# A change to a kernel

A Trainium2 kernel in Tile for eight cores. Each change is traced through the code before it is run; then its result is given, and at the end why.

## The reference

~~~python
import numpy as np
import jax
import jax.numpy as jnp
def _softmax(x, axis=-1):
    return jax.nn.softmax(x, axis=axis)
def _gelu(x):
    return jax.nn.gelu(x, approximate=True)
def _silu(x):
    return jax.nn.silu(x)
def _sigmoid(x):
    return jax.nn.sigmoid(x)
def _layernorm(x, axis=-1, eps=1e-05):
    m = jnp.mean(x, axis=axis, keepdims=True)
    v = jnp.var(x, axis=axis, keepdims=True)
    return (x - m) / jnp.sqrt(v + eps)
def _scatter_add(tgt, idx, src, axis=0):
    return tgt.at[idx].add(src)
def _segment_sum(src, seg, n):
    return jax.ops.segment_sum(src, seg, n)
kernel_name = 'mk_xattn_seq_d1_seqx_r4_473709'
def setup_float32(seed: int=0):
    np.random.seed(seed)
    _w = jnp.asarray
    def _rec_inputs():
        import jax
        import jax.numpy as jnp
        _rk = jax.random.key(0)
        x = -0.000125 + 0.9999 * jax.random.normal(jax.random.fold_in(_rk, 1), (2, 512, 512), jnp.float32)
        _lenS = 512 - jax.random.randint(jax.random.fold_in(_rk, 7), (2,), 0, max(1, 512 // 4) + 1, jnp.int32)
        _lenS2 = 1024 - jax.random.randint(jax.random.fold_in(_rk, 8), (2,), 0, max(1, 1024 // 4) + 1, jnp.int32)
        _ctx_1024P = jax.random.normal(jax.random.fold_in(_rk, 11), (2, 16, 256), jnp.float32)
        _ctx_1024c = jax.random.dirichlet(jax.random.fold_in(_rk, 511), 0.3 * jnp.ones((16,), jnp.float32), (2, 1024))
        _ctx_1024t = jnp.einsum('bsk,bkd->bsd', _ctx_1024c, _ctx_1024P)
        _ctx_1024t = _ctx_1024t * jax.lax.rsqrt(jnp.mean(jnp.square(_ctx_1024t)) + 1e-12) * 0.953939
        ctx_1024 = 4.13588e-05 + 0.999923 * (_ctx_1024t + 0.3 * jax.random.normal(jax.random.fold_in(_rk, 611), (2, 1024, 256), jnp.float32))
        return (x, ctx_1024)
    x, ctx_1024 = _rec_inputs()
    def _L0_xattn_setup():
        import jax, jax.numpy as jnp
        import numpy as np
        EPS = 1e-06
        def _rmsnorm(x, w):
            var = jnp.mean(jnp.square(x), axis=-1, keepdims=True)
            return x * jax.lax.rsqrt(var + EPS) * w
        key = jax.random.key(0)
        ks = jax.random.split(key, 6)
        B, N, M = (4, 1024, 512)
        d_model, memory_dim = (512, 256)
        hidden_states = jax.random.normal(ks[0], (B, N, d_model), dtype=jnp.float32)
        memory = jax.random.normal(ks[1], (B, M, memory_dim), dtype=jnp.float32)
        W_mem = jax.random.normal(ks[2], (d_model, memory_dim), dtype=jnp.float32) / np.sqrt(memory_dim)
        W_gate = jax.random.normal(ks[3], (d_model, 2 * d_model), dtype=jnp.float32) / np.sqrt(2 * d_model)
        b_gate = jax.random.normal(ks[4], (d_model,), dtype=jnp.float32) * 0.01
        norm_w = jnp.ones((d_model,), dtype=jnp.float32)
        return {'hidden_states': hidden_states, 'memory': memory, 'W_mem': W_mem, 'W_gate': W_gate, 'b_gate': b_gate, 'norm_w': norm_w}
    _L0_xattn_all = _L0_xattn_setup()
    _L0_xattn_in = {k: v for k, v in _L0_xattn_all.items() if k in ('W_mem', 'W_gate', 'b_gate', 'norm_w')}
    del _L0_xattn_all
    return {'x': x, 'ctx_1024': ctx_1024, 'L0_xattn_W_mem': _L0_xattn_in['W_mem'], 'L0_xattn_W_gate': _L0_xattn_in['W_gate'], 'L0_xattn_b_gate': _L0_xattn_in['b_gate'], 'L0_xattn_norm_w': _L0_xattn_in['norm_w']}
def reference_float32(x, ctx_1024, L0_xattn_W_mem, L0_xattn_W_gate, L0_xattn_b_gate, L0_xattn_norm_w):
    import jax
    import jax.numpy as jnp
    def _L0_xattn_ref(hidden_states, memory, W_mem, W_gate, b_gate, norm_w):
        import jax, jax.numpy as jnp
        import numpy as np
        EPS = 1e-06
        def _rmsnorm(x, w):
            var = jnp.mean(jnp.square(x), axis=-1, keepdims=True)
            return x * jax.lax.rsqrt(var + EPS) * w
        D = hidden_states.shape[-1]
        memory_proj = jnp.einsum('bme,de->bmd', memory, W_mem)
        scores = jnp.einsum('bnd,bmd->bnm', hidden_states, memory_proj) / jnp.sqrt(jnp.float32(D))
        attn = jax.nn.softmax(scores, axis=-1)
        memory_context = jnp.einsum('bnm,bmd->bnd', attn, memory_proj)
        gate_input = jnp.concatenate([hidden_states, memory_context], axis=-1)
        gate = jax.nn.sigmoid(jnp.einsum('bnf,df->bnd', gate_input, W_gate) + b_gate)
        fused = hidden_states + gate * memory_context
        return _rmsnorm(fused, norm_w)
    x = _L0_xattn_ref(x, ctx_1024, L0_xattn_W_mem, L0_xattn_W_gate, L0_xattn_b_gate, L0_xattn_norm_w)
    return x
_drawn_inputs = setup_float32
def setup_float32(seed=0):
    import zlib
    import numpy as np
    out = dict(_drawn_inputs(seed))
    spreads = {'L0_xattn_norm_w': (1.0, 0.2)}
    factors = {'L0_xattn_b_gate': 53.777}
    for name, (base, spread) in spreads.items():
        noise = np.random.default_rng([zlib.crc32(name.encode()), seed]).standard_normal(out[name].shape)
        drawn = base * np.exp(spread * noise) if base else spread * noise
        out[name] = jnp.asarray(drawn.astype(out[name].dtype))
    for name, factor in factors.items():
        out[name] = (out[name] * factor).astype(out[name].dtype)
    return out
def setup_inputs():
    return {k: jnp.asarray(v).astype(jnp.bfloat16) for k, v in setup_float32(0).items()}
def reference(**inputs):
    out = reference_float32(**{k: v.astype(jnp.float32) for k, v in inputs.items()})
    return jax.tree.map(lambda v: v.astype(jnp.bfloat16), out)
~~~

## The kernel

This version passes the check below.

~~~python
import math
import concourse.bass as bass
import concourse.tile as tile
from concourse import mybir
from concourse.kernels.custom_comms.operand import DstId, remote_transfer
from concourse.libnrt import (
    PhysicalAddress,
    get_dma_mask_from_physical,
    logical_to_physical_core_id,
)
BF = mybir.dt.bfloat16
F32 = mybir.dt.float32
ACTF = mybir.ActivationFunctionType
ALU = mybir.AluOpType
AX = mybir.AxisListType.X
ET = mybir.EngineType
P = 128
D = 512
E = 256
M = 1024
EPS = 1e-6
LANES = (7, 8)
SCALE = 1.0 / (D ** 0.5)
def input_shard_spec():
    return {
        "x": ("core_a", ("core_b", "hbm"), None),
        "ctx_1024": ("core_a", None, None),
        "L0_xattn_W_gate": (("core_b", "hbm"), None),
    }
def phys_of(arm, rank):
    base = arm.logical - arm.logical % 8 - 128 * (arm.logical // 128)
    return logical_to_physical_core_id(base + rank, arm.node_id_4, trn_type="TRN2")
def engines_of(mask):
    return [e for e in range(16) if mask >> e & 1]
def bits(engines):
    return sum(1 << e for e in engines)
def share(tc, cc, sem, src, dst):
    nc = tc.nc
    for arm in tc.SwitchCoreId([ET.Pool]):
        rank = arm.logical % 8
        me = arm.pa.phys
        masks = [get_dma_mask_from_physical(me, phys_of(arm, r)) for r in range(8)]
        taken, transfers = 0, []
        for r in range(rank - rank % 4, rank - rank % 4 + 4):
            if r == rank:
                continue
            use = bits(engines_of(masks[r] & ~taken)[:4])
            taken |= use
            pa = PhysicalAddress.from_phys(phys_of(arm, r))
            transfers.append(
                remote_transfer(
                    dst_ids=[DstId(rid=pa.rid, pnc=pa.pnc)], dma_engine_mask=use,
                    remote_sem=sem.sem, src=src, dst=dst[:, rank % 4],
                )
            )
        cc.remote_dma_fused(transfers)
        nc.gpsimd.tensor_copy(dst[:, rank % 4], src)
def kernel(tc, ins, outs):
    nc = tc.nc
    x_d = ins["x"][0]
    ctx_d = ins["ctx_1024"][0]
    wm_d = ins["L0_xattn_W_mem"]
    wg_d = ins["L0_xattn_W_gate"]
    b_d = ins["L0_xattn_b_gate"]
    nw_d = ins["L0_xattn_norm_w"]
    out_d = outs[0]
    with (
        tc.tile_pool(name="sb", bufs=1) as sb,
        tc.tile_pool(name="ps", bufs=1, space=bass.MemoryType.PSUM) as ps,
    ):
        x = sb.tile([P, D], BF, name="x")
        ctx = sb.tile([P, 8, E], BF, name="ctx")
        wm = sb.tile([P, 4, E], BF, name="wm")
        wg = sb.tile([P, 2 * D], BF, name="wg")
        bias = sb.tile([P, D], BF, name="bias")
        nw = sb.tile([P, D], BF, name="nw")
        ident = sb.tile([P, P], BF, name="ident")
        ones = sb.tile([P, P], BF, name="ones")
        junk = sb.tile([P, D], BF, name="junk")
        xT = sb.tile([P, 4, P], BF, name="xT")
        xwT = sb.tile([P, 2, P], BF, name="xwT")
        ctxT = sb.tile([P, 2, M], BF, name="ctxT")
        wmT = sb.tile([P, 2, D], BF, name="wmT")
        slabx = sb.tile([P, 4, P], BF, name="slabx")
        slabm = sb.tile([P, 2, P], BF, name="slabm")
        g2s = sb.tile([P, 4, P], BF, name="g2s")
        wallx = sb.tile([P, 4, 4, P], BF, name="wallx")
        wallm = sb.tile([P, 4, 2, P], BF, name="wallm")
        allf = sb.tile([P, 8, D], BF, name="allf")
        allr = sb.tile([P, 8], F32, name="allr")
        mx = sb.tile([P, 2], F32, name="mx")
        negm = sb.tile([P, 1], F32, name="negm")
        dm = sb.tile([P, 1], F32, name="dm")
        euler = sb.tile([P, 1], F32, name="euler")
        fa = sb.tile([P, 1], F32, name="fa")
        ex = sb.tile([P, M], BF, name="ex")
        expT = sb.tile([P, 8, P], BF, name="expT")
        s2 = sb.tile([P, 3], F32, name="s2")
        s1 = sb.tile([P, 2], F32, name="s1")
        rs = sb.tile([P, 1], BF, name="rs")
        dfa = sb.tile([P, P], BF, name="dfa")
        cas = sb.tile([P, E], BF, name="cas")
        rbs = sb.tile([P, P], F32, name="rbs")
        cT = sb.tile([P, 2, P], BF, name="cT")
        th = sb.tile([P, D], BF, name="th")
        t1 = sb.tile([P, D], BF, name="t1s")
        f = sb.tile([P, D], BF, name="f")
        seen = sb.tile([P, 1], BF, name="seen")
        fw = sb.tile([P, D], BF, name="fw")
        sq = sb.tile([P, D], BF, name="sq")
        ss = sb.tile([P, 1], F32, name="ss")
        v = sb.tile([P, 2], F32, name="v")
        rstd = sb.tile([P, 1], F32, name="rstd")
        o = sb.tile([P, E], BF, name="o")
        on = sb.tile([P, 8, D], BF, name="on")
        collective = tc.collective(
            replica_groups=[list(range(8))], shared_outs=[wallx[:], wallm[:], allf[:], allr[:]],
            sems=6,
        )
        with collective as cc, tc.manual_schedule():
            sem_x, sem_m = cc.sems[0:2]
            sem_f = (cc.sems[2:4], cc.sems[4:6])
            nc.sync.dma_start(out=x[:], in_=x_d[:, :])
            nc.sync.dma_start(out=wg[:, 0:D], in_=wg_d[:, 0:D])
            ctx_r = ctx_d[:, :].rearrange("(p c) e -> p c e", c=8)
            wm_r = wm_d[:, :].rearrange("(c p) e -> p c e", p=P)
            pairs = [slice(2 * q, 2 * q + 2) for q in range(4)]
            nc.sync.dma_start(out=ctx[:, pairs[0], :], in_=ctx_r[:, pairs[0], :])
            nc.sync.dma_start(out=ctx[:, pairs[1], :], in_=ctx_r[:, pairs[1], :])
            nc.sync.dma_start(out=wm[:, pairs[0], :], in_=wm_r[:, pairs[0], :])
            nc.sync.dma_start(out=wm[:, pairs[1], :], in_=wm_r[:, pairs[1], :])
            nc.sync.dma_start(out=ctx[:, pairs[2], :], in_=ctx_r[:, pairs[2], :])
            nc.sync.dma_start(out=ctx[:, pairs[3], :], in_=ctx_r[:, pairs[3], :])
            nc.sync.dma_start(out=wg[:, D : 2 * D], in_=wg_d[:, D : 2 * D])
            nc.sync.dma_start(out=nw[:], in_=nw_d[:].unsqueeze(0).to_broadcast([P, D]))
            nc.vector.memset(ones[:], 1.0)
            nc.vector.memset(junk[:], 0.0)
            nc.vector.memset(euler[:], math.e)
            nc.gpsimd.affine_select(
                out=ident[:], in_=ones[:], compare_op=ALU.is_equal, fill=0.0, base=0,
                pattern=[[-1, P]], channel_multiplier=1,
            )
            nc.gpsimd.memset(bias[:], 0.0)
            nc.gpsimd.dma_start(out=bias[0:1, :], in_=b_d[:].unsqueeze(0))
            nc.scalar.preload_act_table(ACTF.Exp)
            warm = ps.tile([P, D], F32, name="warm", tag="g", bufs=1)
            for i in range(13):
                nc.tensor.matmul(
                    warm[:, 0:P], junk[:, 0:P], junk[:, 0:P], start=True, stop=True
                )
            t = ps.tile([P, 4, P], BF, name="t0", tag="tr", bufs=2)
            for c in range(4):
                nc.tensor.transpose(t[:, c, :], x[:, c * P : (c + 1) * P], ident[:])
            nc.vector.tensor_copy(xT[:], t[:])
            def slab_turn(half, dst, tag):
                tw = ps.tile([P, 4, P], BF, name="tw", tag=tag, bufs=2 if tag == "tr" else 1)
                for c in range(4):
                    nc.tensor.transpose(
                        tw[:, c, :], wg[:, (4 * half + c) * P : (4 * half + c + 1) * P], ident[:]
                    )
                nc.scalar.copy(dst, tw[:])
            slab_turn(0, slabx[:], "sl")
            share(tc, cc, sem_x, slabx[:], wallx[:])
            def turn(q):
                tag = ("tr", "tr", "sl", "tr")[q]
                t = ps.tile([P, 2, 2, P], BF, name="t1", tag=tag, bufs=2 if tag == "tr" else 1)
                for eb in range(2):
                    for c in range(2):
                        nc.tensor.transpose(
                            t[:, eb, c, :], ctx[:, q * 2 + c, eb * P : (eb + 1) * P], ident[:]
                        )
                copy = nc.scalar.copy if q == 2 else nc.vector.tensor_copy
                copy(ctxT[:, :, q * E : (q + 1) * E], t[:].rearrange("p b c n -> p b (c n)"))
            turn(0)
            turn(1)
            xw = [
                ps.tile([P, P], F32, name="xw0", tag="misc", bufs=1),
                ps.tile([P, P], F32, name="xw1", tag="mc", bufs=1),
            ]
            for d2 in range(2):
                for eb in range(2):
                    for dc in (2 * d2, 2 * d2 + 1):
                        nc.tensor.matmul(
                            xw[eb][:], wm[:, dc, eb * P : (eb + 1) * P], xT[:, dc, :],
                            start=dc == 0, stop=dc == 3,
                        )
            nc.vector.tensor_scalar_mul(xwT[:, 0, :], xw[0][:], SCALE)
            nc.scalar.mul(xwT[:, 1, :], xw[1][:], SCALE)
            turn(2)
            turn(3)
            sc = [
                ps.tile([P, 512], F32, name="sc0", tag="sc0", bufs=1),
                ps.tile([P, 512], F32, name="sc1", tag="sc1", bufs=1),
            ]
            def scores(h, lo, hi):
                for eb in range(2):
                    nc.tensor.matmul(
                        sc[h][:, lo:hi], xwT[:, eb, :], ctxT[:, eb, h * 512 + lo : h * 512 + hi],
                        start=eb == 0, stop=eb == 1,
                    )
            scores(0, 0, 512)
            nc.vector.tensor_reduce(mx[:, 0:1], sc[0][:], axis=AX, op=ALU.max, negate=True)
            slab_turn(1, g2s[:], "tr")
            scores(1, 0, 256)
            scores(1, 256, 512)
            nc.vector.tensor_reduce(mx[:, 1:2], sc[1][:], axis=AX, op=ALU.max, negate=True)
            nc.vector.tensor_tensor(negm[:], mx[:, 0:1], mx[:, 1:2], op=ALU.min)
            nc.scalar.activation(
                ex[:, 0:512], sc[0][:], ACTF.Exp, bias=mx[:, 0:1], accum_out=s2[:, 0:1]
            )
            nc.gpsimd.tensor_tensor(dm[:], negm[:], mx[:, 0:1], op=ALU.subtract)
            nc.gpsimd.tensor_tensor(fa[:], euler[:], dm[:], op=ALU.pow)
            for k in range(2):
                nc.scalar.activation(
                    ex[:, 512 + k * E : 512 + (k + 1) * E], sc[1][:, k * E : (k + 1) * E],
                    ACTF.Exp, bias=negm[:], accum_out=s2[:, 1 + k : 2 + k],
                )
            g = [
                ps.tile([P, E], F32, name="g0", tag="g", bufs=1),
                ps.tile([P, E], F32, name="g1", tag="misc", bufs=1),
            ]
            for h in range(2):
                nc.tensor.matmul(
                    g[h][:], ones[:], bias[:, h * E : (h + 1) * E], start=True, stop=False
                )
            def turn_w(eb):
                tm = ps.tile([P, 4, P], BF, name="tm", tag="sl", bufs=1)
                for c in range(4):
                    nc.tensor.transpose(tm[:, c, :], wm[:, c, eb * P : (eb + 1) * P], ident[:])
                return tm[:].rearrange("p c n -> p (c n)")
            nc.scalar.mul(wmT[:, 0, :], turn_w(0), 0.5)
            mp = ps.tile([P, 2, P], F32, name="mp", tag="mc", bufs=1)
            for eb in range(2):
                for dc in range(4):
                    nc.tensor.matmul(
                        mp[:, eb, :], wm[:, dc, eb * P : (eb + 1) * P], g2s[:, dc, :],
                        start=dc == 0, stop=dc == 3,
                    )
            nc.vector.tensor_copy(slabm[:], mp[:])
            share(tc, cc, sem_m, slabm[:], wallm[:])
            nc.gpsimd.tensor_scalar_mul(dfa[:], ident[:], fa[:])
            cc.wait_inc(sem_x, 12, acquire=[wallx[:]])
            def gate_x(h, chunks):
                for k in chunks:
                    nc.tensor.matmul(
                        g[h][:], xT[:, k, :], wallx[:, 2 * h : 2 * h + 2, k, :],
                        start=False, stop=False,
                    )
            gate_x(0, (0, 1))
            def turn_ex(k, tag, copy):
                t = ps.tile([P, 2, P], BF, name="t4", tag=tag, bufs=2 if tag == "tr" else 1)
                for c in range(2):
                    lo = (2 * k + c) * P
                    nc.tensor.transpose(t[:, c, :], ex[:, lo : lo + P], ident[:])
                copy(expT[:, pairs[k], :], t[:])
            turn_ex(0, "tr", nc.vector.tensor_copy)
            turn_ex(1, "tr", nc.vector.tensor_copy)
            gate_x(0, (2, 3))
            gate_x(1, (0, 1))
            ca = ps.tile([P, E], F32, name="ca", tag="sc0", bufs=1)
            def context_a(chunks):
                for c in chunks:
                    nc.tensor.matmul(
                        ca[:], expT[:, c, :], ctx[:, c, :], start=c == 0, stop=c == 3
                    )
            context_a((0, 1))
            nc.vector.scalar_tensor_tensor(
                s1[:, 0:1], s2[:, 0:1], fa[:], s2[:, 1:2], op0=ALU.mult, op1=ALU.add
            )
            nc.vector.tensor_add(s1[:, 1:2], s1[:, 0:1], s2[:, 2:3])
            turn_ex(2, "mc", nc.vector.tensor_copy)
            with nc.allow_low_precision("broadcast through the PE array in bf16"):
                nc.vector.reciprocal(rs[:], s1[:, 1:2])
            context_a((2,))
            turn_ex(3, "tr", nc.vector.tensor_copy)
            context_a((3,))
            nc.scalar.copy(cas[:], ca[:])
            gate_x(1, (2,))
            cs = [
                ps.tile([P, P], F32, name="cs0", tag="sc1", bufs=1),
                ps.tile([P, P], F32, name="cs1", tag="tr", bufs=2),
            ]
            def context(eb, chunks):
                for c in chunks:
                    nc.tensor.matmul(
                        cs[eb][:], ctx[:, c, eb * P : (eb + 1) * P], expT[:, c, :],
                        start=c == 4, stop=False,
                    )
            def add_a(eb):
                nc.tensor.matmul(
                    cs[eb][:], cas[:, eb * P : (eb + 1) * P], dfa[:], start=False, stop=True
                )
            context(0, (4,))
            rb = ps.tile([P, P], F32, name="rb", tag="mc", bufs=1)
            nc.tensor.matmul(
                rb[:], rs[:].to_broadcast([P, P]), ident[:], start=True, stop=True
            )
            context(1, (4,))
            nc.vector.tensor_copy(rbs[:], rb[:])
            context(0, (5,))
            context(1, (5,))
            context(0, (6, 7))
            add_a(0)
            nc.vector.tensor_mul(cT[:, 0, :], cs[0][:], rbs[:])
            context(1, (6, 7))
            add_a(1)
            nc.vector.tensor_mul(cT[:, 1, :], cs[1][:], rbs[:])
            gate_x(1, (3,))
            nc.vector.tensor_scalar_mul(wmT[:, 1, :], turn_w(1), 0.5)
            cc.wait_inc(sem_m, 12, acquire=[wallm[:]])
            mc = [
                ps.tile([P, E], F32, name="mc0", tag="sc0", bufs=1),
                ps.tile([P, E], F32, name="mc1", tag="mc", bufs=1),
            ]
            halves = [slice(0, E), slice(E, D)]
            for h in range(2):
                for eb in range(2):
                    nc.tensor.matmul(
                        g[h][:], cT[:, eb, :], wallm[:, 2 * h : 2 * h + 2, eb, :],
                        start=False, stop=eb == 1,
                    )
                nc.scalar.activation(th[:, halves[h]], g[h][:], ACTF.Tanh, scale=0.5)
            nc.vector.tensor_copy(seen[:], th[:, 0:1])
            for h in range(2):
                for eb in range(2):
                    nc.tensor.matmul(
                        mc[h][:], cT[:, eb, :], wmT[:, eb, halves[h]], start=eb == 0, stop=eb == 1
                    )
                nc.vector.scalar_tensor_tensor(
                    t1[:, halves[h]], th[:, halves[h]], 1.0, mc[h][:], op0=ALU.add, op1=ALU.mult
                )
            first, second = halves
            for hs in halves:
                nc.vector.tensor_add(f[:, hs], t1[:, hs], x[:, hs])
            nc.vector.tensor_mul(fw[:, first], f[:, first], nw[:, first])
            nc.scalar.preload_act_table_set("natural_log_exp_and_others")
            nc.scalar.activation(
                sq[:, first], f[:, first], ACTF.Square, scale=D ** -0.5, accum_out=ss[:]
            )
            nc.vector.tensor_tensor_reduce(
                out=sq[:, second], in0=f[:, second], in1=f[:, second],
                scale=1.0 / D, scalar=EPS, op0=ALU.mult, op1=ALU.add, accum_out=v[:, 0:1],
            )
            nc.vector.tensor_mul(fw[:, second], f[:, second], nw[:, second])
            nc.scalar.activation(v[:, 1:2], ss[:], ACTF.Ln, bias=v[:, 0:1])
            nc.scalar.activation(rstd[:], v[:, 1:2], ACTF.Exp, scale=-0.5)
            out_r = out_d[:, :, :].rearrange("b (r p) d -> p (b r) d", p=P)
            for arm in tc.SwitchCoreId([ET.Pool, ET.SP, ET.DVE, ET.Activation]):
                rank = arm.logical % 8
                pd = phys_of(arm, 0)
                pa = PhysicalAddress.from_phys(pd)
                every = engines_of(get_dma_mask_from_physical(arm.pa.phys, pd))
                far = rank // 4
                if rank:
                    def send(dst, src, sem, engines):
                        cc.remote_dma(
                            dst, src, remote_sem=sem, pid=pa.pnc, routing_id=pa.rid,
                            dma_engine_mask=bits(engines),
                        )
                    send(allf[:, rank, first], fw[:, first], sem_f[far][0], every[: LANES[far]])
                    send(allr[:, rank : rank + 1], rstd[:], sem_f[far][0], every[7:8])
                    nc.vector.tensor_scalar_mul(o[:], fw[:, second], rstd[:])
                    send(allf[:, rank, second], o[:], sem_f[far][1], every[:8])
                else:
                    nc.vector.tensor_scalar_mul(on[:, 0, :], fw[:], rstd[:])
                    nc.sync.dma_start(out=out_r[:, 0, :], in_=on[:, 0, :])
                    for far in range(2):
                        slots = slice(4, 8) if far else slice(1, 4)
                        cc.wait_inc(
                            sem_f[far][0], (3 + far) * (LANES[far] + 1),
                            acquire=[allf[:, slots, first], allr[:, slots]],
                        )
                        for r in range(slots.start, slots.stop):
                            mul = nc.scalar.mul if r in (3, 7) else nc.vector.tensor_scalar_mul
                            mul(on[:, r, first], allf[:, r, first], allr[:, r : r + 1])
                        nc.sync.dma_start(out=out_r[:, slots, first], in_=on[:, slots, first])
                    for far in range(2):
                        slots = slice(4, 8) if far else slice(1, 4)
                        cc.wait_inc(
                            sem_f[far][1], (3 + far) * 8, acquire=[allf[:, slots, second]]
                        )
                        nc.sync.dma_start(out=out_r[:, slots, second], in_=allf[:, slots, second])
~~~

## The check

Each version is built for the chip and then run in the instruction-level simulator with its race detector on. The run must end, and the outputs must be finite and agree with the reference within bounds. A version can fail by a data race, a semaphore race, a deadlock, NaN or inf, wrong values, a read of memory that it has not written, or a refusal by the build. The simulator fills memory that was never written with NaN and refuses most reads of bytes that still belong to an earlier tile. Tile gives a tile its slot at its first write; tiles of one tag take their slots in the order in which the code first writes them, while other ready work may be reordered; a deadlock over slots is found when the kernel is built.

## Change 1, to the kernel above

~~~diff
--- before.py
+++ after.py
@@ -358,7 +358,7 @@
                             dma_engine_mask=bits(engines),
                         )
                     send(allf[:, rank, first], fw[:, first], sem_f[far][0], every[: LANES[far]])
-                    send(allr[:, rank : rank + 1], rstd[:], sem_f[far][0], every[7:8])
+                    send(allr[:, rank : rank + 1], fa[:], sem_f[far][0], every[7:8])
                     nc.vector.tensor_scalar_mul(o[:], fw[:, second], rstd[:])
                     send(allf[:, rank, second], o[:], sem_f[far][1], every[:8])
                 else:
~~~

### Trace

1. The diff has one hunk, in the `if rank:` arm of the final switch. The second `send` takes its source from `fa[:]` instead of `rstd[:]`. Destination `allr[:, rank : rank + 1]`, semaphore `sem_f[far][0]` and engine list `every[7:8]` are unchanged. Buffers touched: `fa` (SBUF, [P, 1], F32), `rstd` (SBUF, [P, 1], F32), `allr` ([P, 8], F32). No PSUM bank or pool tag changes.

2. Shape and dtype: is the new source legal for the transfer? `fa = sb.tile([P, 1], F32, name="fa")` and `rstd = sb.tile([P, 1], F32, name="rstd")` match. The destination is a [128, 1] slice of F32. Bytes per partition are 4 in both versions, so the transfer needs no cast. That closes the build question.

3. Who writes `fa` before the send? `nc.gpsimd.tensor_tensor(fa[:], euler[:], dm[:], op=ALU.pow)` writes all 128 partitions. `euler` comes from `memset(euler[:], math.e)`, and `dm` from `negm - mx[:, 0:1]`. `fa` is in a bufs=1 pool under its own name, and no later tile takes that slot. The bytes are therefore written, and they are not another tile's.

4. Is the write ordered before the remote read? The tile dependency on `fa` gives a read-after-write edge from the Pool instruction to the send. Later accesses to `fa` are reads: `tensor_scalar_mul(dfa[:], ident[:], fa[:])` and the `scalar_tensor_tensor` into `s1`. Nothing rewrites `fa` afterwards, so no write-after-read pair arises.

5. Do the semaphore counts change? For far = 0, ranks 1 to 3 each send `every[:7]`, which is 7 engines, plus `every[7:8]`, which is 1. That totals 3 × 8 = 24, and the wait is (3+0)·(7+1) = 24. For far = 1, four ranks send 8 + 1 = 9 each, total 36, and the wait is (3+1)·(8+1) = 36. The second semaphores get 3·8 = 24 and 4·8 = 32, matching `(3 + far) * 8`. All are unchanged.

6. Does an earlier send of `fa` create a race at the receiver? Rank 0 reads `allr[:, slots]` only after `wait_inc` with `acquire=[..., allr[:, slots]]`. Each rank writes its own column, once. The order among increments on `sem_f[far][0]` is immaterial because the wait needs the entire total. `allr` has no earlier local user on rank 0, so an early arrival overwrites nothing in use.

7. Does `rstd` keep a reader and does its chain still complete? `tensor_scalar_mul(o[:], fw[:, second], rstd[:])` still reads it on ranks 1 to 7, and rank 0 uses it for `on[:, 0, :]`. No needed wait is lost with the removed read.

8. What does rank 0 compute with the value? `mul(on[:, r, first], allf[:, r, first], allr[:, r : r + 1])` runs for r = 1, 2, 3 and for 4 to 7. `allf[:, r, first]` holds `fw[:, first]`, which is `f * nw` without the RMS factor. The correct output needs `rstd = exp(-0.5 * ln(mean square + EPS))`. After the change it is multiplied by `fa`.

9. What is `fa`? With `negate=True`, `mx[:, 0] = -max0` and `mx[:, 1] = -max1`. `negm = min(-max0, -max1) = -max(max0, max1)`. So `dm = negm + max0`, which is at most 0, and `fa = exp(max0 - max)`, in (0, 1]. Where the first 512 keys hold the maximum, `fa` is exactly 1; elsewhere it is smaller.

10. Could `fa` equal `rstd` closely enough? `x` has unit spread, and `f = x + gate * context`, since `t1 = (tanh + 1) * mc` with the 0.5 folded into `wmT`. The mean square of `f` is at or above roughly 1 for typical rows, with the context adding to it. `rstd` thus varies by row with `f`, likely below 1 by a sizeable factor. `fa` follows the difference between two score maxima, which is unrelated. For about half of the rows it is 1, and for the others it can be a small fraction. Columns 0 to 255 of ranks 1 to 7 come out with wrong row scale; columns 256 to 511 remain right because `o` uses `rstd`.

11. Can NaN or inf come first? `dm` is at most 0, so `pow(e, dm)` is finite and at most 1. The product with finite `fw` is finite. That question closes.

12. Weighing: sources are written and ordered, counts agree, and shapes match. The fault met on every schedule is the scale of the first half of seven of the eight row blocks on each chip group, finite but unrelated to the RMS norm. The forecast is wrong values at the output comparison.

Verdict before the run: it gives wrong values (chance of passing: 2 in 100).

### Result

The version gave wrong values.

~~~text
AssertionError: relative error 1.142176e-01 > 2e-2
assert 0.11421759522389754 < 0.02
~~~

## Trying a fix

Steps 8 to 10 found it: relative error 0.1142 against 2e-2 comes from rank 0 multiplying `allf[:, r, first]` by the softmax factor in `fa`. The send from `fa` stays; `fa`, dead after `dfa` and `s1`, must hold the RMS factor before it.

~~~diff
--- before.py
+++ after.py
@@ -345,4 +345,5 @@
             nc.scalar.activation(v[:, 1:2], ss[:], ACTF.Ln, bias=v[:, 0:1])
             nc.scalar.activation(rstd[:], v[:, 1:2], ACTF.Exp, scale=-0.5)
+            nc.scalar.activation(fa[:], v[:, 1:2], ACTF.Exp, scale=-0.5)
             out_r = out_d[:, :, :].rearrange("b (r p) d -> p (b r) d", p=P)
             for arm in tc.SwitchCoreId([ET.Pool, ET.SP, ET.DVE, ET.Activation]):
~~~

The second Exp puts the same fp32 factor in `fa` that `rstd` holds, so `allr` again receives what rank 0 needs. The new risk is the overwrite of `fa`: its readers on Pool and VectorE come earlier in the code, and Tile orders the write after them and the send after the write. No count, shape or tile size changes, and no wait closes a cycle. A pass is likely. Chance of passing: 95 in 100.

The patched version passed the check.

The run confirms that the send may stay on `fa` once it holds the RMS factor; the patched version was not run on a chip. The patch cures the fault: rank 0 again receives `rstd`'s value. It gives up sending the softmax factor, whose last readers come earlier, and adds a second ACTIVATE. One Exp into `fa` with `rstd`'s readers moved to it would be another repair; no run tested that.

## Why change 1 failed

The rule is the reference's `_rmsnorm`, `x * jax.lax.rsqrt(var + EPS) * w`, read against the code: the first half travels as `f * nw`, so the scalar that travels with it has to be the missing root factor. Before the change that send took `rstd`, which protected these columns. Columns 256 to 511 use `o`, already scaled by the sender, and block 0 is scaled locally. A chip would return wrong values too, since the arithmetic itself is wrong; not run.

The trace in hindsight. The forecast was right, and by the real cause. Steps 8 and 9 decided it. Recounted, the totals are 24, 36, 24 and 32, as the trace has them. One detail of step 9 is false: it speaks of the first 512 keys. `ctx_r` is built with `"(p c) e -> p c e"`, c=8, so the first 512 score columns are chunks 0 to 3, the keys 8p + c with c below 4. The formula for `fa` and the verdict do not depend on it. Step 10 rested partly on a guess: the size of `rstd` ("likely below 1 by a sizeable factor") and the share of rows with `fa` equal to 1 ("about half") come from no printed number. The failing run settles that the two scales differ enough to exceed the bound. The patched version passes with the send still on `fa`, which bears out that the value was at fault and not the transfer.

To carry over. When a change swaps the source of a transfer for another tile of the same shape and dtype, follow the value to the receiver's arithmetic: ordering, counts and legality can all hold while the factor means something else.
